# Quantised gated projection block followed by a two-expert routed feed-forward layer

A Trainium2 kernel in raw Bass, and a series of changes to it. Each change is traced through the code, then its result is given.

The kernel normalises four batches of tokens, smooths and rounds activations and weights, multiplies them on PE with a SiLU gate between, and adds the result to `res`. It then normalises again, computes router logits, picks two experts from the summed logits and runs their feed-forward weights in pairs, with operands split into a high and a low part. During the quantised part and the router the eight PSUM banks serve as four slots, and `SLOT_USES` fixes the order of uses in each: `fill` waits for `drained[i]` to reach the use's index, and a drain waits for `filled[i]` to pass it. ACT drains, casts and applies activations, DVE does reductions and combinations, Pool does powers and low parts, and SP issues the loads and stores. Counting semaphores such as `hid_ready`, `h_ready`, `prod_done`, `y_ready` and `y_free` order the engines in the expert part.

## The inputs

The reference program's inputs, by name, type and shape:

~~~text
x: float32 [4, 512, 512]
fside_BxS2xS2_0: float32 [4, 512, 512]
ctx_1024: float32 [4, 512, 256]
L0_ffn_gate_w: float32 [8, 512]
L0_ffn_w1: float32 [8, 512, 2048]
L0_ffn_b1: float32 [8, 2048]
L0_ffn_w2: float32 [8, 2048, 512]
L0_ffn_b2: float32 [8, 512]
~~~

## The kernel

This version passes the check below. Parts that the changes do not touch are left out, as marked.

~~~python
from contextlib import ExitStack
import concourse.bass as bass
from concourse import mybir
ALU = mybir.AluOpType
ACT = mybir.ActivationFunctionType
F32 = mybir.dt.float32
F32R = mybir.dt.float32r
BF16 = mybir.dt.bfloat16
U32 = mybir.dt.uint32
AX = mybir.AxisListType
ds = bass.ds
P = 128
QEPS = 1e-06
QMAX = 127.0
LN_EPS = 1e-05
ROUND = 12582912.0
EULER = 2.718281828459045
def xattn_ffn(
    nc: bass.Bass,
    x: bass.AP,
    gate_up: bass.AP,
    ctx_w: bass.AP,
# ... lines 23 to 28 left out
):
    B, T, D = x.shape
    O = gate_up.shape[1]
    I = ctx_w.shape[2]
    E, _, DFF = w1.shape
    TOPK = 2
    TT = T // P
    KD = D // P
    KI = I // P
    OT = O // P
    H = KD // 2
    NT = B * TT
    FW = 2 * P
    EP = DFF // FW
    PAIRS = TOPK * EP
    NU = PAIRS * 2
# ... lines 45 to 51 left out
    b1_v = b1.rearrange("e (u f) -> (e u) f", f=P)
    with ExitStack() as ctx:
        def sb(name, shape, dt=F32, stack=ctx):
            return stack.enter_context(nc.sbuf_tensor(name, shape, dt))
        def sem(name):
            return ctx.enter_context(nc.semaphore(name))
        def each(name):
            return [sem(f"{name}{b}") for b in range(B)]
        slot = [ctx.enter_context(nc.psum_tensor(f"slot{i}", [P, 2, 512], F32)) for i in range(4)]
        bank = [slot[i // 2][:, i % 2, :] for i in range(8)]
        SLOT_USES = (
            ("w.3.0 c.1 x.2.1 p1.0.1 wq1.1.0 x.3.1 a.0 r1.3 p1.2.1 s1.3 wq1.3.0 xq1.3.1 p1.3.0 wq2.1 c.3 a.3 xq2.2 "
             "r2.3 s2.3 wq2.3 p2.3.0 y.1.1 y.2.1 r.0 "),
            ("w.2.0 w.3.1 x.2.0 xq1.0.0 wq1.0.0 x.3.0 wq1.1.1 xq1.2.0 xq1.2.1 wq1.2.1 c.2 wq1.3.1 xq2.1 p2.1.0 "
             "y.0.0 wq2.2 p2.2.1 p2.3.1 y.1.0 y.2.0 e r.2 "),
            ("w.0.1 w.1.0 x.0.1 x.1.1 w.2.1 s1.0 r1.1 xq1.1.0 xq1.1.1 s1.1 p1.1.0 wq1.2.0 s1.2 p1.2.0 xq2.0 s2.0 "
             "p2.0.0 a.2 s2.1 p2.1.1 xq2.3 y.3.1 r.3 "),
            ("w.0.0 w.1.1 x.0.0 x.1.0 r1.0 c.0 xq1.0.1 wq1.0.1 p1.0.0 r1.2 p1.1.1 r2.0 xq1.3.0 a.1 wq2.0 r2.1 "
             "p2.0.1 p1.3.1 r2.2 y.0.1 s2.2 p2.2.0 y.3.0 r.1 "),
        )
        SLOTS = [uses.split() for uses in SLOT_USES]
        ALL_DRAINED = [len(uses) for uses in SLOTS]
        def place(use):
            for i, uses in enumerate(SLOTS):
                if use in uses:
                    return i, uses.index(use)
        res = sb("res", [P, NT, D])
        N_OP = 14
        B11H, B11L, B21H, B21L, B22H, B22L, T1H, T1L, T3H, T3L, T2H, T2L, T4L, T4H = range(N_OP)
        HI_AT = ((B11H, B21H), (T1L, B22H))
        LO_AT = ((B11L, B21L), (T3L, B22L))
        FULL_AT = ((T2H, T4H), (T1H, T3H))
        ident = sb("ident", [P, P])
        ones = sb("ones", [P, P])
        iota = sb("iota", [P, 2 * E])
        neg_half = sb("neg_half", [P, 4])
        half = sb("half", [P, 4])
        euler = sb("euler", [P, NT])
        gwt = sb("gwt", [P, KD, 2 * E], F32R)
        gwt_full = sb("gwt_full", [P, KD, E])
        logits = sb("logits", [2 * E, B, T])
        tok_sum = sb("tok_sum", [P, KD, B])
        tok_total = sb("tok_total", [P, KD])
        sum_row = sb("sum_row", [P, E])
        top_v = sb("top_v", [P, 8])
        top_i = sb("top_i", [P, 8], U32)
        top_f = sb("top_f", [P, 8])
        onehot = sb("onehot", [P, TOPK, 2 * E])
        picked = sb("picked", [P, NT, 2 * E])
        lk = sb("lk", [P, TOPK, NT])
        lmin = sb("lmin", [P, NT])
        lmax = sb("lmax", [P, NT])
        lsub = sb("lsub", [P, NT])
        lpow = sb("lpow", [P, NT])
        is_top = sb("is_top", [P, TOPK, NT])
        lexp = sb("lexp", [P, TOPK, NT])
# ... lines 108 to 116 left out
        def batch_sb(name, shape, dt=F32):
            return [sb(f"{name}{b}", shape, dt, early) for b in range(B)]
        xf = [sb(f"xf{tp}", [P, N_OP, H * T], F32, early) for tp in range(2)]
        def part(tp, i, n=1):
            return xf[tp][:, i:i + n, :].rearrange("p o t -> p (o t)")
# ... lines 122 to 140 left out
        XV_AT = ((B11H, 2), (B21H, 2), (B22H, 2), (T2L, 2))
        XQ_AT = (T2H, T1H, T3H, T2L)
        WQ_AT = (T4H, T1L, T3L, T4L)
# ... lines 144 to 149 left out
        def whole(tp, i):
            return xo[tp][:, i, :, :].rearrange("p k t -> p (k t)")
# ... lines 152 to 166 left out
        def block_a(f, h):
            return raw1[:, H * h:H * h + H, f * P:f * P + P]
        A11, A12, A21, A22 = block_a(0, 0), block_a(0, 1), block_a(1, 0), block_a(1, 1)
        S1, S2, S3, S4 = (ssum[:, i, :, :] for i in range(4))
        A_PLAIN = (A11, A12, A21, A22)
        A_OF = (A11, S2, A12, S3, S1, A22, S4)
        T_ORDER = (1, 3, 4, 5)
        B_OF = ((B11H, B11L), (T2H, T2L), (B21H, B21L), (T3H, T3L), (T1H, T1L), (T4H, T4L), (B22H, B22L))
# ... lines 175 to 208 left out
        TILES = ((0, 0), (1, 0), (1, 1), (0, 1))
        TILE_BANK = (x_bank, p_bank, w_bank, x_bank)
# ... lines 211 to 213 left out
        def _(sp):
            sp.dma_start(gw_rows, gate_w).then_inc(gw_load, 16)
            sp.dma_start(b1_rows[:, :], b1_v).then_inc(b1_load, 16)
            def load_x(b):
                sp.dma_start(res[:, b * TT:(b + 1) * TT, :], x_v[b]).then_inc(x_load[b], 16)
            def load_w(b):
                sp.dma_start(wv[b][:, :, :], wt_v[b]).then_inc(w_load[b], 16)
# ... lines 221 to 231 left out
            def value_of(k):
                return sp.value_load(top_i[0:1, k:k + 1], min_val=0, max_val=E - 1)
            expert = [value_of(0)]
            def load_w1(p):
                sp.dma_start(raw1[:, :, :], w1_v[ds(expert[p // EP], 1), p % EP].rearrange("e p k f -> (e p) k f")
                             ).then_inc(raw1_load, 16)
            def load_w2(p):
                sp.dma_start(raw2[:, :, :], w2_v[ds(expert[p // EP], 1), p % EP].rearrange("e f r d -> (e f) r d")
                             ).then_inc(raw2_load, 16)
# ... lines 241 to 243 left out
            for k in range(TOPK):
                sp.dma_start(b2_row[:, k, :], b2[ds(expert[k], 1), :].to_broadcast([P, D])).then_inc(b2_load, 16)
            for p in range(1, PAIRS):
                sp.wait_ge(a_ops_ready, 7 * p)
# ... lines 248 to 255 left out
            for b in range(B - 1):
                sp.wait_ge(y_free, before + (b + 1) * TT)
                sp.dma_start(out_v[b], res[:, b * TT:(b + 1) * TT, :]).then_inc(stored, 16)
            for j in range(TT):
                sp.wait_ge(y_free, before + (B - 1) * TT + j + 1)
                sp.dma_start(out_v[B - 1, :, j, :], res[:, (B - 1) * TT + j, :]).then_inc(stored, 16)
            sp.wait_ge(stored, 16 * (B - 1 + TT))
        @block.gpsimd
        def _(pool):
# ... lines 265 to 270 left out
            g.iota(iota[:, :], pattern=[[0, 2], [1, E]], base=0, channel_multiplier=0,
                   allow_small_or_imprecise_dtypes=True)
            pool.wait_ge(pool_link, 1)
            g.affine_select(out=ident[:, :], in_=ident[:, :], compare_op=ALU.not_equal, fill=1.0, base=0,
                            pattern=[[-1, P]], channel_multiplier=1).then_inc(consts_ready, 1)
            def inv_std(b, c):
                pool.wait_ge(var_ready[b], c)
                g.tensor_tensor(rstd[c - 1][b][:, :], var_e[c - 1][b][:, :], neg_half[:, :], ALU.pow
                                ).then_inc(rstd_ready[b], 1)
                pool.wait_ge(rstd_ready[b], c)
                g.tensor_tensor(nmr[c - 1][b][:, :], nmean[c - 1][b][:, :], rstd[c - 1][b][:, :], ALU.mult
                                ).then_inc(nmr_ready[b], 1)
            def root(b, c):
                n = KD if c == 1 else KI
                pool.wait_ge(ratio_ready[b], c)
                g.tensor_tensor(sroot[b][:, 0:n], ratio[b][:, 0:n], half[:, 0:n], ALU.pow).then_inc(root_ready[b], 1)
            def smooth_weight(b, c):
                w, n = (wv[b], D) if c == 1 else (cv[b], I)
                pool.wait_ge(srow_ready[b], c)
                for j in range(OT):
                    g.tensor_tensor(w[:, j, :], w[:, j, :], rows[b][:, 0:n], ALU.mult).then_inc(wmul_ready[b], 1)
            def round_weight(b, c):
                w = wv[b] if c == 1 else cv[b]
                pool.wait_ge(wscale_ready[b], c)
                for j in range(OT):
                    g.tensor_scalar(w[:, j, :], w[:, j, :], rscale[b][:, 1, j:j + 1], ROUND, ALU.mult, ALU.add
                                    ).then_inc(wr_ready[b], 1)
            def gate_up_product(b, h):
                for j in range(H * h, H * h + H):
                    pool.wait_ge(silu_ready[b], j + 1)
                    g.tensor_tensor(xv[b][:, j, 0:I], xv[b][:, j, 0:I], xv[b][:, j, I:O], ALU.mult
                                    ).then_inc(a_ready[b], 1)
            def add_residual(b, h):
                slot_i, n = place(f"p2.{b}.{h}")
                pool.wait_ge(drained[slot_i], n + 1)
                for j in range(H * h, H * h + H):
                    r = res[:, b * TT + j, :]
                    g.tensor_tensor(r, r, wv[b][:, j, :], ALU.add).then_inc(res_added[b], 1)
            inv_std(0, 1)
            inv_std(1, 1)
# ... lines 311 to 344 left out
            round_weight(2, 2)
            root(3, 2)
            smooth_weight(3, 2)
            add_residual(1, 1)
            round_weight(3, 2)
            add_residual(2, 0)
            inv_std(1, 2)
            add_residual(2, 1)
            add_residual(3, 0)
            inv_std(2, 2)
            inv_std(3, 2)
            pool.sem_inc(sums_ready, 4)
            def hid_lo(p, tp, i):
                pool.wait_ge(hid_ready, 8 + 8 * (2 * p + tp) + 2 * i + 2)
                g.tensor_tensor(h_lo[:, i, :], hid[i][:, :], h_hi[:, i, :].bitcast(F32), ALU.subtract
                                ).then_inc(h_ready, 1)
            def weight_sums(p):
                pool.wait_ge(raw1_in, p + 1)
                g.tensor_tensor(S1, A21, A22, ALU.add).then_inc(sums_ready, 1)
                pool.wait_ge(sums_ready, 4 * p + 5)
                g.tensor_tensor(S2, S1, A11, ALU.subtract).then_inc(sums_ready, 1)
                g.tensor_tensor(S3, A11, A21, ALU.subtract).then_inc(sums_ready, 1)
                pool.wait_ge(sums_ready, 4 * p + 6)
                g.tensor_tensor(S4, A12, S2, ALU.subtract).then_inc(sums_ready, 1)
            def weight_lo(p, i):
                pool.wait_ge(a_hi_ready, 7 * p + 7 + i + 1)
                g.tensor_tensor(a_lo[:, i, :, :], A_OF[i], a_hi[:, i, :, :].bitcast(F32), ALU.subtract
                                ).then_inc(a_ops_ready, 1)
            def down_lo(p, n, f):
                pool.wait_ge(w2_hi_ready, 2 * p + 2 + n + 1)
                g.tensor_tensor(w2_lo[:, f, :], raw2[:, f, :], w2_hi[:, f, :].bitcast(F32), ALU.subtract
                                ).then_inc(w2_ready, 1)
            def pair(p, final):
# ... lines 378 to 383 left out
                if not final:
                    weight_lo(p, 1)
                    weight_lo(p, 2)
                hid_lo(p, 1, 1)
                hid_lo(p, 1, 2)
                hid_lo(p, 1, 3)
                if not final:
                    weight_lo(p, 3)
                    weight_lo(p, 4)
                    weight_lo(p, 5)
                    weight_lo(p, 6)
                    down_lo(p, 0, 1)
                    down_lo(p, 1, 0)
            def first_pair():
                hid_lo(0, 0, 0)
                hid_lo(0, 0, 1)
                pool.wait_ge(lsub_ready, 1)
                g.tensor_tensor(lpow[:, :], euler[:, :], lsub[:, :], ALU.pow).then_inc(lexp_ready, 1)
                hid_lo(0, 0, 2)
                hid_lo(0, 0, 3)
                weight_sums(0)
                for i in range(4):
                    hid_lo(0, 1, i)
                for i in range(7):
                    weight_lo(0, i)
                down_lo(0, 0, 1)
                down_lo(0, 1, 0)
            first_pair()
            with pool.Fori(1, PAIRS - 1) as p:
                pair(p, False)
            pair(PAIRS - 1, True)
        @block.tensor
        def _(pe):
# ... lines 417 to 424 left out
            def fill(use):
                i, n = place(use)
                if n:
                    pe.wait_ge(drained[i], n)
                return slot[i], filled[i]
            def emptied(use):
                i, n = place(use)
                pe.wait_ge(drained[i], n + 1)
            def raw_weight(b, h):
                pe.wait_ge(w_load[b], 16)
                ps, full = fill(f"w.{b}.{h}")
                for k in range(H):
                    for j in range(OT):
                        at = (H * h + k) * P
                        last = t.transpose(ps[:, k, j * P:(j + 1) * P], wv[b][:, j, at:at + P], ident[:, :])
                last.then_inc(full, 1)
            def raw_context(b):
                pe.wait_ge(c_load[b], 16)
                ps, full = fill(f"c.{b}")
                for k in range(KI):
                    for j in range(OT):
                        last = t.transpose(ps[:, k, j * P:(j + 1) * P], cv[b][:, j, k * P:(k + 1) * P], ident[:, :])
                last.then_inc(full, 1)
# ... lines 448 to 455 left out
            def spread(dst, col):
                return t.transpose(dst, col.to_broadcast([P, P]), ident[:, :])
# ... lines 458 to 482 left out
            def scale_row(b, c):
                pe.wait_ge(wscale_ready[b], c)
                ps, full = fill(f"s{c}.{b}")
                for j in range(OT):
                    last = spread(ps[:, 0, j * P:(j + 1) * P], scale[b][:, 1, j:j + 1])
                last.then_inc(full, 1)
# ... lines 489 to 518 left out
            def router(b):
                ps, full = fill(f"r.{b}")
                n = 0
                for h in range(KD // H):
                    pe.wait_ge(lo_ready[b], h + 1)
                    hi, lo = HI_AT[b % 2][h], LO_AT[b % 2][h]
                    for k in range(H):
                        for rows_used, v in ((2 * E, hi), (E, lo)):
                            last = t.matmul(ps[0:rows_used, 0, :], gwt[:, H * h + k, 0:rows_used],
                                            xo[b // 2][:, v, k, :], start=(n == 0), stop=(n == 2 * KD - 1),
                                            skip_group_check=True)
                            n += 1
                last.then_inc(full, 1)
            def expert_sums():
                pe.wait_ge(tok_ready, 1)
                ps, full = fill("e")
                for k in range(KD):
                    last = t.matmul(ps[:, 0, 0:E], tok_total[:, k:k + 1].to_broadcast([P, P]), gwt_full[:, k, :],
                                    start=(k == 0), stop=(k == KD - 1))
                last.then_inc(full, 1)
            def logit_columns(b):
                if b == 0:
                    emptied("e")
                emptied(f"r.{b}")
                for j in range(TT):
                    at = (b * TT + j) * 2 * E
                    last = t.transpose(bank[3][:, at:at + 2 * E], logits[:, b, j * P:j * P + P],
                                       ident[0:2 * E, 0:2 * E])
                last.then_inc(logcol_ps, 1)
            raw_weight(0, 0)
            raw_weight(0, 1)
            raw_weight(1, 0)
            raw_weight(1, 1)
            normed(0, 0)
            normed(0, 1)
            raw_weight(2, 0)
            normed(1, 0)
            normed(1, 1)
            raw_weight(3, 0)
# ... lines 558 to 652 left out
            def down(p, tp, s, i, f, start):
                q = 2 * p + tp
                pe.wait_ge(h_ready, 4 + 4 * q + i + 1)
                for j in range(TT):
                    if start:
                        pe.wait_ge(y_free, 8 * q + TT * s + j + 1)
                    n = 0
                    for a, v in ((h_hi, w2_hi), (h_hi, w2_lo), (h_lo, w2_hi)):
# ... lines 661 to 664 left out
                    if not start:
                        last.then_inc(y_ready, 1)
                return last
            def pair(p, first, final):
                for tp in range(2):
# ... lines 670 to 691 left out
                    down(p, tp, 1, 3, 0, False)
            def plain(q, n):
                f, s = TILES[n]
                b = 2 * q + s
                m = 0
                for h in range(KD // H):
                    if q == 0:
                        pe.wait_ge(a_ops_ready, 2 * f + h + 1)
                    pe.wait_ge(lo_ready[b], h + 1)
                    hi, lo = HI_AT[s][h], LO_AT[s][h]
                    for k in range(H):
                        for a, v in ((a_hi, hi), (a_hi, lo), (a_lo, hi)):
                            last = t.matmul(TILE_BANK[n], a[:, 2 * f + h, k, :], xo[q][:, v, k, :],
                                            start=(m == 0), stop=(m == 3 * KD - 1))
                            m += 1
                last.then_inc(prod_done, 1 if n < 3 else 4)
            def first_pair():
                for tp in range(2):
                    pe.wait_ge(hid_ready, 8 + 8 * tp)
                    plain(tp, 0)
                    if tp == 0:
                        router(3)
                    plain(tp, 1)
                    if tp == 0:
                        for b in range(B):
                            logit_columns(b)
                    plain(tp, 2)
                    pe.wait_ge(hid_ready, 8 + 8 * tp + 2)
                    plain(tp, 3)
                    if tp == 0:
                        pe.wait_ge(w2_ready, 2)
                    down(0, tp, 0, 0, 0, True)
                    down(0, tp, 0, 1, 1, False)
                    last = down(0, tp, 1, 2, 1, True)
                    if tp == 1:
                        last.then_inc(w2_free, 1)
                    down(0, tp, 1, 3, 0, False)
                pe.wait_ge(hid_ready, 8 + 16)
# ... lines 730 to 735 left out
        def _(act):
            s = nc.scalar
            def normalise(b, c):
                act.wait_ge(nmr_ready[b], c)
                for j in range(H if c == 2 and b == B - 1 else TT):
                    s.activation(xv[b][:, j, :], res[:, b * TT + j, :], ACT.Identity, bias=nmr[c - 1][b][:, j:j + 1],
                                 scale=rstd[c - 1][b][:, j:j + 1]).then_inc(xn_ready[b] if c == 1 else xn2_ready[b], 1)
            sums = [0]
            def summed(ins):
                sums[0] += 1
                ins.then_inc(mom_link, 1)
                act.wait_ge(mom_link, sums[0])
# ... lines 748 to 760 left out
            def drain(use):
                i, n = place(use)
                act.wait_ge(filled[i], n + 1)
                return slot[i], drained[i]
            def keep_smooth_row(b, c):
                n = D if c == 1 else I
                ps, _ = drain(f"r{c}.{b}")
                s.copy(rows[b][:, 0:n], ps[:, 1, 0:n]).then_inc(srow_ready[b], 1)
            def round_x(b, c):
                n = D if c == 1 else I
                act.wait_ge(xscale_ready[b], c)
                for j in range(TT):
                    v = xv[b][:, j, 0:n]
                    s.activation(v, v, ACT.Copy, bias=ROUND, scale=rscale[b][:, 0, j:j + 1]).then_inc(xr_ready[b], 1)
            def integers_x(b, c, h):
                act.wait_ge(wmul_ready[b], OT * c)
                ps, empty = drain(f"xq{c}.{b}.{h}" if c == 1 else f"xq2.{b}")
                s.activation(xq[b][:, H * h:H * h + H, :], ps[:, :, :], ACT.Copy, bias=-ROUND).then_inc(empty, 1)
            def integers_w(b, c, h):
                ps, empty = drain(f"wq{c}.{b}.{h}" if c == 1 else f"wq2.{b}")
                s.activation(wq[b][:, H * h:H * h + H, :], ps[:, :, :], ACT.Copy, bias=-ROUND).then_inc(empty, 1)
            def keep_scale_row(b, c):
                ps, empty = drain(f"s{c}.{b}")
                s.copy(wsc_row[b][:, :], ps[:, 0, :]).then_inc(empty, 1)
            def gate(b, h):
                i, n = place(f"p1.{b}.{h}")
                act.wait_ge(drained[i], n + 1)
                for j in range(H * h, H * h + H):
                    s.activation(xv[b][:, j, 0:I], xv[b][:, j, 0:I], ACT.Silu).then_inc(silu_ready[b], 1)
            def keep_full(b, h):
                ps, empty = drain(f"y.{b}.{h}")
                for k in range(H):
                    ins = s.activation(part(b // 2, FULL_AT[b % 2][h])[:, k * T:(k + 1) * T], ps[:, k, :], ACT.Copy,
                                       accum_out=tok_sum[:, H * h + k, b:b + 1])
                ins.then_inc(empty, 1)
            def keep_summed(b, h):
                ps, empty = drain(f"y.{b}.{h}")
                act.wait_ge(part_ready[b], 1)
                s.copy(part(b // 2, FULL_AT[b % 2][h]), ps[:, :, :].rearrange("p k t -> p (k t)")).then_inc(empty, 1)
            def keep_hi(b, h):
                i, n = place(f"y.{b}.{h}")
                act.wait_ge(drained[i], n + 1)
                s.copy(whole(b // 2, HI_AT[b % 2][h]), part(b // 2, FULL_AT[b % 2][h])).then_inc(hi_ready[b], 1)
            def operand_hi(tp, at, sums):
                hi, lo = at
                act.wait_ge(tsum_ready[tp], sums)
                s.copy(whole(tp, hi), part(tp, lo)).then_inc(thi_ready[tp], 1)
            def keep_logits(b):
                ps, empty = drain(f"r.{b}")
                s.copy(logits[:, b, :], ps[0:2 * E, 0, :]).then_inc(empty, 1)
            def plain_hi(i):
                s.copy(a_hi[:, i, :, :], A_PLAIN[i]).then_inc(a_hi_ready, 1 if i < 3 else 4)
            def weight_hi(i):
                s.copy(a_hi[:, i, :, :], A_OF[i]).then_inc(a_hi_ready, 1)
            def down_hi(f):
                s.copy(w2_hi[:, f, :], raw2[:, f, :]).then_inc(w2_hi_ready, 1)
            act.wait_ge(consts_ready, 1)
            s.preload_act_table(ACT.Silu)
            moments(0, 1)
            moments(1, 1)
            normalise(0, 1)
            normalise(1, 1)
# ... lines 823 to 886 left out
            integers_w(3, 2, 0)
            normalise(1, 2)
            keep_full(1, 0)
            keep_full(1, 1)
            keep_hi(1, 0)
            keep_hi(1, 1)
            normalise(2, 2)
            normalise(3, 2)
            keep_full(2, 0)
            keep_full(3, 0)
            keep_summed(2, 1)
            keep_summed(3, 1)
            keep_hi(2, 0)
            keep_hi(2, 1)
            keep_hi(3, 0)
            keep_hi(3, 1)
            s.activation(gelu_warm[:, :], half[:, 0:1], ACT.Gelu_apprx_tanh)
            keep_logits(0)
            keep_logits(1)
            act.sem_inc(hid_ready, 8)
            act.sem_inc(e1_ready, 2)
            act.wait_ge(raw1_load, 16)
            for i in range(4):
                plain_hi(i)
            keep_logits(2)
            act.wait_ge(raw2_load, 16)
            down_hi(1)
            down_hi(0)
            def gelu(p, i, f, src):
                bias = b1_now[:, f:f + 1]
                s.activation(h_hi[:, i, :], src, ACT.Gelu_apprx_tanh, bias=bias).then_inc(hid_ready, 1)
                s.activation(hid[i][:, :], src, ACT.Gelu_apprx_tanh, bias=bias).then_inc(hid_ready, 1)
            def first_pair():
                act.wait_ge(b1_ready, 1)
                s.copy(b1_now[:, :], b1_col[:, 0:2]).then_inc(b1_ready, 1)
                act.wait_ge(b1_ready, 2)
                for tp in range(2):
                    act.wait_ge(h_ready, 4 + 4 * tp)
                    for n in range(4):
                        act.wait_ge(prod_done, 7 * tp + n + 1)
                        gelu(0, n, TILES[n][0], TILE_BANK[n])
                        if tp == 0 and n == 0:
                            keep_logits(3)
                    if tp == 0:
                        operand_hi(0, (T2H, T2L), 4)
                        operand_hi(0, (T3H, T3L), 4)
                        operand_hi(0, (T1H, T1L), 4)
                        operand_hi(0, (T4H, T4L), 4)
                act.wait_ge(prod_done, 14)
                act.wait_ge(sums_ready, 8)
                for i in range(7):
                    weight_hi(i)
                act.wait_ge(raw2_in, 1)
                act.wait_ge(w2_free, 1)
                down_hi(1)
                act.wait_ge(y_ready, 16)
                down_hi(0)
            def pair(p, first, final):
                for tp in range(2):
                    q = 2 * p + tp
                    refill = tp == 1 and not final
                    def next_hi(i):
                        if refill:
                            act.wait_ge(prod_done, 14 * p + 7 + i + 1)
                            weight_hi(i)
                    act.wait_ge(prod_done, 7 * q + 1)
                    act.wait_ge(h_ready, 4 + 4 * q)
                    s.copy(e1[:, :], x_bank).then_inc(e1_ready, 1)
                    if tp == 0:
                        s.copy(b1_now[:, :], b1_col[:, ds(2 * p, 2)]).then_inc(b1_ready, 1)
                        act.wait_ge(b1_ready, p + 2)
                    if refill:
# ... lines 959 to 979 left out
                    if refill:
                        act.wait_ge(raw2_in, p + 1)
                        act.wait_ge(w2_free, p + 1)
                        down_hi(1)
                        act.wait_ge(y_ready, 16 * p + 16)
                        down_hi(0)
            first_pair()
# ... lines 987 to 991 left out
        def _(dve):
            v = nc.vector
            chain = [0]
            def link(ins):
                chain[0] += 1
                ins.then_inc(dve_link, 1)
                dve.wait_ge(dve_link, chain[0])
# ... lines 999 to 1004 left out
            def drain(use):
                i, n = place(use)
                dve.wait_ge(filled[i], n + 1)
                return slot[i], drained[i]
            def emptied(use):
                i, n = place(use)
                dve.wait_ge(drained[i], n + 1)
            def moments(b, c):
# ... lines 1013 to 1024 left out
                v.tensor_scalar(nmean[c - 1][b][:, :], mv[b][:, :, 0], -1.0, None, ALU.mult)
                v.tensor_scalar(var_e[c - 1][b][:, :], mv[b][:, :, 1], LN_EPS, None, ALU.add).then_inc(var_ready[b], 1)
            def abs_max(dst, src):
                return v.tensor_reduce(dst, src, AX.X, ALU.max, apply_absolute_value=True)
            def amax_w(b, h):
                ps, empty = drain(f"w.{b}.{h}")
                abs_max(peak[0][b][:, 1, H * h:H * h + H], ps[:, :, :]).then_inc(empty, 1)
            def amax_c(b):
                ps, empty = drain(f"c.{b}")
                abs_max(peak[1][b][:, 1, :], ps[:, :, :]).then_inc(empty, 1)
            def amax_x(b, h):
                ps, empty = drain(f"x.{b}.{h}")
                abs_max(peak[0][b][:, 0, H * h:H * h + H], ps[:, :, :]).then_inc(empty, 1)
            def ratio_of(b, c, n):
                link(v.tensor_scalar(clip[b][:, :, 0:n], peak[c - 1][b][:, :, :], QEPS, None, ALU.max))
                link(v.reciprocal(crec[b][:, 0:n], clip[b][:, 1, 0:n]))
                v.tensor_tensor(ratio[b][:, 0:n], clip[b][:, 0, 0:n], crec[b][:, 0:n], ALU.mult
                                ).then_inc(ratio_ready[b], 1)
            def ratio_x(b):
                for h in range(KD // H):
                    emptied(f"w.{b}.{h}")
                    emptied(f"x.{b}.{h}")
                ratio_of(b, 1, KD)
            def ratio_a(b):
                ps, empty = drain(f"a.{b}")
                abs_max(peak[1][b][:, 0, :], ps[:, :, :]).then_inc(empty, 1)
                emptied(f"a.{b}")
                emptied(f"c.{b}")
                ratio_of(b, 2, KI)
            def inverse(b, c):
                n = KD if c == 1 else KI
                dve.wait_ge(root_ready[b], c)
                link(v.tensor_scalar(smooth[b][:, 1, 0:n], sroot[b][:, 0:n], QEPS, None, ALU.max))
                v.reciprocal(smooth[b][:, 0, 0:n], smooth[b][:, 1, 0:n]).then_inc(smooth_ready[b], 1)
            def row_scales(b, m, w, ready):
                link(abs_max(rmax[b][:, w, :], m))
                link(v.tensor_scalar(scale[b][:, w, :], rmax[b][:, w, :], QEPS, 1.0 / QMAX, ALU.max, ALU.mult))
                v.reciprocal(rscale[b][:, w, :], scale[b][:, w, :]).then_inc(ready[b], 1)
            def smooth_x(b, c):
# ... lines 1064 to 1067 left out
                m = xv[b][:, :, 0:n]
                v.tensor_tensor(m, m, row, ALU.mult).then_inc(empty, 1)
                emptied(f"r{c}.{b}")
                row_scales(b, m, 0, xscale_ready)
            def scale_w(b, c):
                dve.wait_ge(wmul_ready[b], OT * c)
                row_scales(b, (wv if c == 1 else cv)[b][:, :, :], 1, wscale_ready)
            def dequant(b, c, h):
# ... lines 1076 to 1078 left out
                for j in range(H):
                    ins = v.scalar_tensor_tensor(out=dst[:, H * h + j, :], in0=ps[:, j, :],
                                                 scalar=scale[b][:, 0, H * h + j:H * h + j + 1], in1=wsc_row[b][:, :],
                                                 op0=ALU.mult, op1=ALU.mult)
                ins.then_inc(empty, 1)
            def keep_lo(b, h):
                dve.wait_ge(hi_ready[b], h + 1)
                tp, p = b // 2, b % 2
                v.tensor_tensor(whole(tp, LO_AT[p][h]), part(tp, FULL_AT[p][h]),
                                whole(tp, HI_AT[p][h]).bitcast(F32), ALU.subtract).then_inc(lo_ready[b], 1)
            def difference(tp, n, dst, a, c, op=ALU.subtract):
                v.tensor_tensor(part(tp, dst), part(tp, a), part(tp, c), op).then_inc(tsum_ready[tp], 1)
                dve.wait_ge(tsum_ready[tp], n)
            def last_operands(tp):
                difference(tp, 1, T2L, T3H, T1H)
                difference(tp, 2, T2L, T2L, T2H, ALU.add)
            def middle_operands(tp, n):
                if n == 3:
                    dve.wait_ge(prod_done, 7 + 7 * tp)
                    difference(tp, 3, T1L, T1H, T2H)
                else:
                    difference(tp, 4, T3L, T3H, T1H)
            def fourth_operand(tp):
                v.tensor_tensor(part(tp, T4L), part(tp, T4H), part(tp, T2L), ALU.subtract).then_inc(t4_sum, 1)
                dve.wait_ge(t4_sum, tp + 1)
            def operand_lo(tp, n):
                hi, lo = ((T2H, T2L), (T3H, T3L), (T1H, T1L), (T4H, T4L))[n]
                dve.wait_ge(thi_ready[tp], n + 1)
                v.tensor_tensor(whole(tp, lo), part(tp, lo), whole(tp, hi).bitcast(F32), ALU.subtract
                                ).then_inc(t_ready[tp], 1)
            def normalise_last():
                b = B - 1
                dve.wait_ge(nmr_ready[b], 2)
                for j in range(H, TT):
                    v.tensor_scalar(xv[b][:, j, :], res[:, b * TT + j, :], rstd[1][b][:, j:j + 1],
                                    nmr[1][b][:, j:j + 1], ALU.mult, ALU.add).then_inc(xn_last, 1)
            def add_last_residual():
                emptied(f"p2.{B - 1}.1")
                for j in range(H, TT):
                    r = res[:, (B - 1) * TT + j, :]
                    v.tensor_tensor(r, r, wv[B - 1][:, j, :], ALU.add).then_inc(res_last, 1)
            def token_sums(b):
                ps, _ = drain(f"y.{b}.1")
                v.tensor_reduce(tok_sum[:, H:2 * H, b], ps[:, :, :], AX.X, ALU.add).then_inc(part_ready[b], 1)
            def token_total():
                for b in range(B):
                    emptied(f"y.{b}.0")
                for b in range(2):
                    emptied(f"y.{b}.1")
                    dve.wait_ge(part_ready[2 + b], 1)
                v.tensor_reduce(tok_total[:, :], tok_sum[:, :, :], AX.X, ALU.add).then_inc(tok_ready, 1)
            def choose_experts():
                ps, empty = drain("e")
                v.tensor_copy(sum_row[:, :], ps[:, 0, 0:E]).then_inc(empty, 1)
                emptied("e")
                link(v.max(top_v[:, :], sum_row[:, :]))
                v.max_index(top_i[:, :], top_v[:, :], sum_row[:, :]).then_inc(top_ready, 1)
            def pick_experts():
                dve.wait_ge(top_ready, 1)
                link(v.tensor_copy(top_f[:, :], top_i[:, :]))
                for k in range(TOPK):
                    link(v.tensor_scalar(onehot[:, k, :], iota[:, :], top_f[:, k:k + 1], None, ALU.is_equal))
            def pick_logits():
                dve.wait_ge(logcol_ps, B)
                cols = bank[3][:, 0:2 * NT * E].rearrange("p (n e) -> p n e", e=2 * E)
                for k in range(TOPK):
                    link(v.tensor_tensor(picked[:, :, :], cols,
                                         onehot[:, k:k + 1, :].to_broadcast([P, NT, 2 * E]), ALU.mult))
                    link(v.tensor_reduce(lk[:, k, :], picked[:, :, :], AX.X, ALU.add))
                v.tensor_tensor(lmin[:, :], lk[:, 0, :], lk[:, 1, :], ALU.min)
                link(v.tensor_tensor(lmax[:, :], lk[:, 0, :], lk[:, 1, :], ALU.max))
                v.tensor_tensor(lsub[:, :], lmin[:, :], lmax[:, :], ALU.subtract).then_inc(lsub_ready, 1)
                v.tensor_tensor(is_top[:, 0, :], lk[:, 0, :], lk[:, 1, :], ALU.is_ge)
                link(v.tensor_tensor(is_top[:, 1, :], lk[:, 1, :], lk[:, 0, :], ALU.is_ge))
            def pick_bias():
                rows_of = b1_all[:, :].rearrange("p (e u) -> p u e", e=E)
                for k in range(TOPK):
                    link(v.tensor_tensor(picked[:, :, 0:E], rows_of,
                                         onehot[:, k:k + 1, 0:E].to_broadcast([P, 2 * EP, E]), ALU.mult))
                    link(v.tensor_reduce(b1_col[:, 2 * k * EP:2 * (k + 1) * EP], picked[:, :, 0:E], AX.X, ALU.add))
                dve.sem_inc(b1_ready, 1)
            def first_weights():
                for i in range(4):
                    dve.wait_ge(a_hi_ready, i + 1)
                    v.tensor_tensor(a_lo[:, i, :, :], A_PLAIN[i], a_hi[:, i, :, :].bitcast(F32), ALU.subtract
                                    ).then_inc(a_ops_ready, 1 if i < 3 else 4)
            def first_down_weights():
                dve.wait_ge(raw2_load, 16)
                for n, f in enumerate((1, 0)):
                    dve.wait_ge(w2_hi_ready, n + 1)
                    v.tensor_tensor(w2_lo[:, f, :], raw2[:, f, :], w2_hi[:, f, :].bitcast(F32), ALU.subtract
                                    ).then_inc(w2_ready, 1)
# ... lines 1171 to 1243 left out
            moments(3, 2)
            keep_lo(0, 0)
            normalise_last()
            keep_lo(0, 1)
            token_sums(2)
            token_sums(3)
            token_total()
            keep_lo(1, 0)
            choose_experts()
            dve.sem_inc(comb_ready, 15)
            dve.sem_inc(h_ready, 4)
            keep_lo(1, 1)
            keep_lo(2, 0)
            keep_lo(2, 1)
            pick_experts()
            keep_lo(3, 0)
            first_weights()
            keep_lo(3, 1)
            pick_bias()
            first_down_weights()
            pick_logits()
            def token_weights():
                dve.wait_ge(lexp_ready, 1)
                for k in range(TOPK):
                    v.tensor_tensor(lexp[:, k, :], lpow[:, :], is_top[:, k, :], ALU.max)
                link(v.tensor_scalar(lden[:, :], lpow[:, :], 1.0, None, ALU.add))
                link(v.reciprocal(lrec[:, :], lden[:, :]))
                for k in range(TOPK):
                    ins = v.tensor_tensor(rw[:, k * EP:(k + 1) * EP, :], lexp[:, k:k + 1, :].to_broadcast([P, EP, NT]),
                                          lrec[:, :].unsqueeze(1).to_broadcast([P, EP, NT]), ALU.mult)
                link(ins)
            def bias_rows(p):
                dve.wait_ge(y_free, TT + NT * p + 2 * TT)
                for k in range(TOPK):
                    r = res[:, ds(p, 1), :].rearrange("p o d -> p (o d)")
                    weight = rw[:, k * EP, ds(p, 1)]
                    v.scalar_tensor_tensor(out=r, in0=b2_row[:, k, :], scalar=weight, in1=r,
                                           op0=ALU.mult, op1=ALU.add).then_inc(dve_link, 1)
                    dve.wait_ge(dve_link, chain[0] + TOPK * p + k + 1)
            def outputs(p, tp):
                for s in range(2):
                    for j in range(TT):
                        n = (2 * tp + s) * TT + j
                        dve.wait_ge(y_ready, NT * p + n + 1)
                        r = res[:, n, :]
                        v.scalar_tensor_tensor(out=r, in0=y_bank[j][:, :],
                                               scalar=rw[:, ds(p, 1), n:n + 1].rearrange("p a b -> p (a b)"),
                                               in1=r, op0=ALU.mult, op1=ALU.add).then_inc(y_free, 1)
            def first_pair():
                last_operands(0)
                fourth_operand(0)
                middle_operands(0, 3)
                middle_operands(0, 4)
                token_weights()
                outputs(0, 0)
                for n in range(4):
                    operand_lo(0, n)
                last_operands(1)
                fourth_operand(1)
                dve.wait_ge(b2_load, 16 * TOPK)
                bias_rows(0)
                outputs(0, 1)
            def pair(p, first, final):
                for tp in range(2):
                    q = 2 * p + tp
                    def combine(dst, src, other):
                        v.tensor_tensor(dst[:, :], src, other[:, :], ALU.add).then_inc(comb_ready, 1)
                    dve.wait_ge(prod_done, 7 * q + 2)
                    dve.wait_ge(e1_ready, q + 1)
                    dve.wait_ge(h_ready, 4 + 4 * q)
                    combine(e2, p_bank, e1)
# ... lines 1315 to 1340 left out
LINKS = 44
_INS = ["x", "fside_BxS2xS2_0", "ctx_1024", "L0_ffn_gate_w", "L0_ffn_w1", "L0_ffn_b1", "L0_ffn_w2", "L0_ffn_b2"]
_OUT = (4, 512, 512)
def kernel(**inputs):
# ... lines 1345 to 1349 left out
    for name in _INS:
        a = np.ascontiguousarray(inputs[name])
        arrays[f"in_{name}"] = a
        args.append(nc.dram_tensor(f"in_{name}", a.shape, mybir.dt.from_np(a.dtype), kind="ExternalInput").ap())
    args.append(nc.dram_tensor("out_x", _OUT, F32, kind="ExternalOutput").ap())
# ... lines 1355 to 1358 left out
~~~

## The check

Each version is built for the chip and then run in the instruction-level simulator with its race detector on. The run must end, and the outputs must be finite and agree with the reference within bounds. A version can fail by a data race (a PSUM bank conflict among them), a semaphore race, a deadlock, NaN or inf, wrong values, a read of memory that it has not written, or a refusal by the build. The simulator fills memory that was never written with NaN and refuses most reads of bytes that still belong to an earlier tile.

## Change 1, to the kernel above

~~~diff
--- before.py
+++ after.py
@@ -89,7 +89,6 @@
         euler = sb("euler", [P, NT])
         gwt = sb("gwt", [P, KD, 2 * E], F32R)
         gwt_full = sb("gwt_full", [P, KD, E])
-        logits = sb("logits", [2 * E, B, T])
         tok_sum = sb("tok_sum", [P, KD, B])
         tok_total = sb("tok_total", [P, KD])
         sum_row = sb("sum_row", [P, E])
@@ -354,6 +353,8 @@
             inv_std(2, 2)
             inv_std(3, 2)
             pool.sem_inc(sums_ready, 4)
+            pool.wait_ge(lsub_ready, 1)
+            g.tensor_tensor(lpow[:, :], euler[:, :], lsub[:, :], ALU.pow).then_inc(lexp_ready, 1)
             def hid_lo(p, tp, i):
                 pool.wait_ge(hid_ready, 8 + 8 * (2 * p + tp) + 2 * i + 2)
                 g.tensor_tensor(h_lo[:, i, :], hid[i][:, :], h_hi[:, i, :].bitcast(F32), ALU.subtract
@@ -395,12 +396,8 @@
                     down_lo(p, 0, 1)
                     down_lo(p, 1, 0)
             def first_pair():
-                hid_lo(0, 0, 0)
-                hid_lo(0, 0, 1)
-                pool.wait_ge(lsub_ready, 1)
-                g.tensor_tensor(lpow[:, :], euler[:, :], lsub[:, :], ALU.pow).then_inc(lexp_ready, 1)
-                hid_lo(0, 0, 2)
-                hid_lo(0, 0, 3)
+                for i in range(4):
+                    hid_lo(0, 0, i)
                 weight_sums(0)
                 for i in range(4):
                     hid_lo(0, 1, i)
@@ -542,7 +539,7 @@
                 emptied(f"r.{b}")
                 for j in range(TT):
                     at = (b * TT + j) * 2 * E
-                    last = t.transpose(bank[3][:, at:at + 2 * E], logits[:, b, j * P:j * P + P],
+                    last = t.transpose(bank[3][:, at:at + 2 * E], wsc_row[b][0:2 * E, j * P:j * P + P],
                                        ident[0:2 * E, 0:2 * E])
                 last.then_inc(logcol_ps, 1)
             raw_weight(0, 0)
@@ -807,7 +804,7 @@
                 s.copy(whole(tp, hi), part(tp, lo)).then_inc(thi_ready[tp], 1)
             def keep_logits(b):
                 ps, empty = drain(f"r.{b}")
-                s.copy(logits[:, b, :], ps[0:2 * E, 0, :]).then_inc(empty, 1)
+                s.copy(wsc_row[b][0:2 * E, :], ps[0:2 * E, 0, :]).then_inc(empty, 1)
             def plain_hi(i):
                 s.copy(a_hi[:, i, :, :], A_PLAIN[i]).then_inc(a_hi_ready, 1 if i < 3 else 4)
             def weight_hi(i):
@@ -896,13 +893,13 @@
             keep_full(3, 0)
             keep_summed(2, 1)
             keep_summed(3, 1)
+            s.activation(gelu_warm[:, :], half[:, 0:1], ACT.Gelu_apprx_tanh)
+            keep_logits(0)
             keep_hi(2, 0)
             keep_hi(2, 1)
+            keep_logits(1)
             keep_hi(3, 0)
             keep_hi(3, 1)
-            s.activation(gelu_warm[:, :], half[:, 0:1], ACT.Gelu_apprx_tanh)
-            keep_logits(0)
-            keep_logits(1)
             act.sem_inc(hid_ready, 8)
             act.sem_inc(e1_ready, 2)
             act.wait_ge(raw1_load, 16)
@@ -925,9 +922,9 @@
                     for n in range(4):
                         act.wait_ge(prod_done, 7 * tp + n + 1)
                         gelu(0, n, TILES[n][0], TILE_BANK[n])
-                        if tp == 0 and n == 0:
+                        if tp == 0 and n == 1:
                             keep_logits(3)
-                    if tp == 0:
+                    if tp == 1:
                         operand_hi(0, (T2H, T2L), 4)
                         operand_hi(0, (T3H, T3L), 4)
                         operand_hi(0, (T1H, T1L), 4)
@@ -1253,13 +1250,13 @@
             dve.sem_inc(comb_ready, 15)
             dve.sem_inc(h_ready, 4)
             keep_lo(1, 1)
+            pick_experts()
+            pick_bias()
             keep_lo(2, 0)
             keep_lo(2, 1)
-            pick_experts()
+            first_weights()
             keep_lo(3, 0)
-            first_weights()
             keep_lo(3, 1)
-            pick_bias()
             first_down_weights()
             pick_logits()
             def token_weights():
@@ -1292,14 +1289,14 @@
             def first_pair():
                 last_operands(0)
                 fourth_operand(0)
+                last_operands(1)
+                fourth_operand(1)
+                token_weights()
+                outputs(0, 0)
                 middle_operands(0, 3)
                 middle_operands(0, 4)
-                token_weights()
-                outputs(0, 0)
                 for n in range(4):
                     operand_lo(0, n)
-                last_operands(1)
-                fourth_operand(1)
                 dve.wait_ge(b2_load, 16 * TOPK)
                 bias_rows(0)
                 outputs(0, 1)
~~~

The change stores the router logits in `wsc_row` instead of `logits`, computes `lpow` ahead of all `hid_lo` calls, and reorders ACT and DVE work around the first pair. Two things are to be checked: whether every earlier read of `wsc_row[b]` is finished before `keep_logits(b)` overwrites it, and whether the new orders of `operand_hi`, `outputs(0, 0)`, `middle_operands` and `keep_logits` leave no circular wait.

`dequant` reads `wsc_row[b]` and increments its slot's drain count on its last instruction. Ahead of `keep_logits(0)` ACT drains y.2.0, y.3.0, y.2.1 and y.3.1, of index 19 in slot 1, 22 in slot 3, 22 in slot 0 and 21 in slot 2. `fill` waits for `drained[i]` to reach such an index. The last `p1` or `p2` uses in those slots stand at 17, 21, 20 and 19. Every earlier read is finished.

`keep_logits(0)` and `keep_logits(1)` now come ahead of `keep_hi` calls of batches 2 and 3, but `router(0)` and `router(1)` wait for `lo_ready` of their own batches, which DVE raises before it waits for `hi_ready[2]`. ACT runs `keep_logits(3)` after the `gelu` of n = 1 and before it waits for `prod_done` 3, so PE passes all four `logit_columns`. `pick_logits` then raises `lsub_ready`, and Pool goes on to `hid_lo`, whose waits 10 to 16 the four `gelu` calls meet.

`h_ready` 8 lets `down` supply the eight counts of `outputs(0, 0)`. `middle_operands` next needs `prod_done` 7, already given by `plain(0, 3)`, and brings `tsum_ready[0]` to 4 for `operand_hi`. PE issues `plain(1, 3)` before the `down` calls that need `outputs(0, 1)`, so ACT reaches `operand_hi` and no wait closes a circle.

Verdict: it passes the check.

Result: the version passed the check.

## Change 2, to the kernel above

~~~diff
--- before.py
+++ after.py
@@ -354,6 +354,8 @@
             inv_std(2, 2)
             inv_std(3, 2)
             pool.sem_inc(sums_ready, 4)
+            pool.wait_ge(lsub_ready, 1)
+            g.tensor_tensor(lpow[:, :], euler[:, :], lsub[:, :], ALU.pow).then_inc(lexp_ready, 1)
             def hid_lo(p, tp, i):
                 pool.wait_ge(hid_ready, 8 + 8 * (2 * p + tp) + 2 * i + 2)
                 g.tensor_tensor(h_lo[:, i, :], hid[i][:, :], h_hi[:, i, :].bitcast(F32), ALU.subtract
@@ -542,7 +544,7 @@
                 emptied(f"r.{b}")
                 for j in range(TT):
                     at = (b * TT + j) * 2 * E
-                    last = t.transpose(bank[3][:, at:at + 2 * E], logits[:, b, j * P:j * P + P],
+                    last = t.transpose(bank[3][:, at:at + 2 * E], wsc_row[b][0:2 * E, j * P:j * P + P],
                                        ident[0:2 * E, 0:2 * E])
                 last.then_inc(logcol_ps, 1)
             raw_weight(0, 0)
@@ -807,7 +809,7 @@
                 s.copy(whole(tp, hi), part(tp, lo)).then_inc(thi_ready[tp], 1)
             def keep_logits(b):
                 ps, empty = drain(f"r.{b}")
-                s.copy(logits[:, b, :], ps[0:2 * E, 0, :]).then_inc(empty, 1)
+                s.copy(wsc_row[b][0:2 * E, :], ps[0:2 * E, 0, :]).then_inc(empty, 1)
             def plain_hi(i):
                 s.copy(a_hi[:, i, :, :], A_PLAIN[i]).then_inc(a_hi_ready, 1 if i < 3 else 4)
             def weight_hi(i):
@@ -1253,13 +1255,13 @@
             dve.sem_inc(comb_ready, 15)
             dve.sem_inc(h_ready, 4)
             keep_lo(1, 1)
+            pick_experts()
+            pick_bias()
             keep_lo(2, 0)
             keep_lo(2, 1)
-            pick_experts()
+            first_weights()
             keep_lo(3, 0)
-            first_weights()
             keep_lo(3, 1)
-            pick_bias()
             first_down_weights()
             pick_logits()
             def token_weights():
@@ -1292,14 +1294,14 @@
             def first_pair():
                 last_operands(0)
                 fourth_operand(0)
+                last_operands(1)
+                fourth_operand(1)
+                token_weights()
+                outputs(0, 0)
                 middle_operands(0, 3)
                 middle_operands(0, 4)
-                token_weights()
-                outputs(0, 0)
                 for n in range(4):
                     operand_lo(0, n)
-                last_operands(1)
-                fourth_operand(1)
                 dve.wait_ge(b2_load, 16 * TOPK)
                 bias_rows(0)
                 outputs(0, 1)
~~~

The change stores the logits in `wsc_row`, adds a Pool computation of `lpow` before `first_pair`, and reorders DVE work before and inside `first_pair`. Two things are to be checked: whether every Pool write of `lpow` is ordered before `token_weights` reads it through `lexp_ready`, and whether ACT's `operand_hi` waits on `tsum_ready[0]` can be met with `outputs(0, 0)` ahead of `middle_operands`.

Pool now issues `g.tensor_tensor(lpow[:, :], euler[:, :], lsub[:, :], ALU.pow)` twice: before `hid_lo` is defined, and inside `first_pair` after `hid_lo(0, 0, 1)`. Both wait for `lsub_ready` 1, which orders each after DVE but not after the other. Between them Pool waits for `hid_ready` 10 and 12, raised by `gelu` for n = 0 and 1 after `prod_done` 1 and 2. Neither counts the first power, so the second write of `lpow` is unordered against the first: a data race.

The second write is also unordered against `token_weights`, which `lexp_ready` 1 already admits. Whether or not DVE has read `lpow` by then, the second write meets the first one unordered. The Trainium skill's GPSIMD page says that each core serves the same partitions of every instruction in turn; both writes carry the same values, so a chip would not be harmed.

`operand_hi` needs `tsum_ready[0]` 4. All four `gelu` calls precede it, so `outputs(0, 0)` gets its eight `y_ready` counts and `middle_operands` follows.

Verdict: it fails with a data race.

Result: the version failed with a data race.

~~~text
RaceCondition: Single-core race (core 0)
WRITE(lpow) without proper synchronization with prior op WRITE(lpow) which is Pool instruction #131, but this WRITE is only synchronized with Pool instructions through #130.
Prior Instruction I-547 :  PL TensorTensor wait:S[lsub_ready]>=1 out=[dt.float32@lpow_set:[[16, 128], [1, 16]]] in=[dt.float32@euler_set:[[16, 128], [1, 16]], dt.float32@lsub_set:[[16, 128], [1, 16]]] op=AluOpType.pow  update:S[lexp_ready]++1
Current Instruction I-553 :  PL TensorTensor wait:S[lsub_ready]>=1 out=[dt.float32@lpow_set:[[16, 128], [1, 16]]] in=[dt.float32@euler_set:[[16, 128], [1, 16]], dt.float32@lsub_set:[[16, 128], [1, 16]]] op=AluOpType.pow  update:S[lexp_ready]++1
~~~

## Change 3, to the kernel above

~~~diff
--- before.py
+++ after.py
@@ -61,11 +61,11 @@
         bank = [slot[i // 2][:, i % 2, :] for i in range(8)]
         SLOT_USES = (
             ("w.3.0 c.1 x.2.1 p1.0.1 wq1.1.0 x.3.1 a.0 r1.3 p1.2.1 s1.3 wq1.3.0 xq1.3.1 p1.3.0 wq2.1 c.3 a.3 xq2.2 "
-             "r2.3 s2.3 wq2.3 p2.3.0 y.1.1 y.2.1 r.0 "),
+             "r2.3 s2.3 wq2.3 p2.3.0 y.1.1 y.2.1 "),
             ("w.2.0 w.3.1 x.2.0 xq1.0.0 wq1.0.0 x.3.0 wq1.1.1 xq1.2.0 xq1.2.1 wq1.2.1 c.2 wq1.3.1 xq2.1 p2.1.0 "
              "y.0.0 wq2.2 p2.2.1 p2.3.1 y.1.0 y.2.0 e r.2 "),
             ("w.0.1 w.1.0 x.0.1 x.1.1 w.2.1 s1.0 r1.1 xq1.1.0 xq1.1.1 s1.1 p1.1.0 wq1.2.0 s1.2 p1.2.0 xq2.0 s2.0 "
-             "p2.0.0 a.2 s2.1 p2.1.1 xq2.3 y.3.1 r.3 "),
+             "p2.0.0 a.2 s2.1 p2.1.1 xq2.3 y.3.1 r.0 r.3 "),
             ("w.0.0 w.1.1 x.0.0 x.1.0 r1.0 c.0 xq1.0.1 wq1.0.1 p1.0.0 r1.2 p1.1.1 r2.0 xq1.3.0 a.1 wq2.0 r2.1 "
              "p2.0.1 p1.3.1 r2.2 y.0.1 s2.2 p2.2.0 y.3.0 r.1 "),
         )
@@ -908,6 +908,7 @@
             act.wait_ge(raw1_load, 16)
             for i in range(4):
                 plain_hi(i)
+            keep_logits(1)
             keep_logits(2)
             act.wait_ge(raw2_load, 16)
             down_hi(1)
@@ -1280,22 +1281,25 @@
                     v.scalar_tensor_tensor(out=r, in0=b2_row[:, k, :], scalar=weight, in1=r,
                                            op0=ALU.mult, op1=ALU.add).then_inc(dve_link, 1)
                     dve.wait_ge(dve_link, chain[0] + TOPK * p + k + 1)
+            def outputs_of(p, tp, s):
+                for j in range(TT):
+                    n = (2 * tp + s) * TT + j
+                    dve.wait_ge(y_ready, NT * p + n + 1)
+                    r = res[:, n, :]
+                    v.scalar_tensor_tensor(out=r, in0=y_bank[j][:, :],
+                                           scalar=rw[:, ds(p, 1), n:n + 1].rearrange("p a b -> p (a b)"),
+                                           in1=r, op0=ALU.mult, op1=ALU.add).then_inc(y_free, 1)
             def outputs(p, tp):
-                for s in range(2):
-                    for j in range(TT):
-                        n = (2 * tp + s) * TT + j
-                        dve.wait_ge(y_ready, NT * p + n + 1)
-                        r = res[:, n, :]
-                        v.scalar_tensor_tensor(out=r, in0=y_bank[j][:, :],
-                                               scalar=rw[:, ds(p, 1), n:n + 1].rearrange("p a b -> p (a b)"),
-                                               in1=r, op0=ALU.mult, op1=ALU.add).then_inc(y_free, 1)
+                outputs_of(p, tp, 0)
+                outputs_of(p, tp, 1)
             def first_pair():
                 last_operands(0)
                 fourth_operand(0)
+                token_weights()
+                outputs_of(0, 0, 0)
                 middle_operands(0, 3)
                 middle_operands(0, 4)
-                token_weights()
-                outputs(0, 0)
+                outputs_of(0, 0, 1)
                 for n in range(4):
                     operand_lo(0, n)
                 last_operands(1)
~~~

The change moves use `r.0` from slot 0 to slot 2, adds a `keep_logits(1)` call after the `plain_hi` loop, and splits `outputs` so that half precedes `middle_operands`. Two things are to be checked: whether PE fills slot 2 in the order `y.3.1`, `r.0`, `r.3`, and whether each `keep_logits(1)` call reads slot 3 while it holds `r.1` and keeps `drained[3]` matching its use count.

Slot 2 now ends with y.3.1 at index 21, r.0 at 22 and r.3 at 23, so `fill` waits for `drained[2]` 22 and 23. ACT drains them in that order, by `keep_summed(3, 1)`, `keep_logits(0)` and, in `first_pair`, `keep_logits(3)`. The list and the drains agree.

Slot 3 has 24 uses, and r.1 is index 23. The `keep_logits(1)` after `keep_logits(0)` waits for `filled[3]` 24, writes `logits[:, 1, :]` and raises `drained[3]` to 24. The added call waits for the same 24, already true, writes the same bytes and makes 25. Between them ACT waits only for `raw1_load`, a DMA's count. Nothing there covers the first copy, and issue order on ACT is not completion, so the two writes of `logits` race.

`drained[3]` at 24 also marks the slot empty while the second copy reads it, and meets `emptied` for r.1 in `logit_columns(1)`. Those transposes follow `plain(0, 1)`, whose `a_ops_ready` wait for 4 needs `plain_hi(3)`; the added copy comes directly after that loop, so the write pair is met first.

Verdict: it fails with a data race.

Result: the version failed with a data race.

~~~text
RaceCondition: Single-core race (core 0)
WRITE(logits) without proper synchronization with prior op WRITE(logits) which is Activation instruction #183, but this WRITE is only synchronized with Activation instructions through #176.
Prior Instruction I-3086 : ACT TensorCopy wait:S[filled3]>=24 out=[dt.float32@logits_set+512:[[2048, 16], [1, 512]]] in=[dt.float32@slot3_set:[[1024, 16], [1, 512]]]  update:S[drained3]++1
Current Instruction I-3095 : ACT TensorCopy wait:S[filled3]>=24 out=[dt.float32@logits_set+512:[[2048, 16], [1, 512]]] in=[dt.float32@slot3_set:[[1024, 16], [1, 512]]]  update:S[drained3]++1
~~~
